# A change to a kernel

A Trainium2 kernel in raw Bass. Each change is traced through the code before it is run; then its result is given, and at the end why.

## The inputs

From the reference program:

~~~python
kernel_name = 'mk_gnn_resnorm_d2_gnn_r32_424d79'
~~~

The reference program's inputs, by name, type and shape:

~~~text
x: float32 [3125, 128]
src: int32 [100000]
dst: int32 [100000]
edge_type_9: int32 [100000]
L0_gnn_W_msg: float32 [128, 128]
L0_gnn_b_msg: float32 [128]
L0_gnn_edge_embed: float32 [9, 128]
L0_gnn_W_ih: float32 [384, 128]
L0_gnn_W_hh: float32 [384, 128]
L0_gnn_b_ih: float32 [384]
L0_gnn_b_hh: float32 [384]
L1_gnn_w_self1: float32 [128, 256]
L1_gnn_w_neigh1: float32 [128, 256]
L1_gnn_b1: float32 [256]
L1_gnn_w_self2: float32 [256, 128]
L1_gnn_w_neigh2: float32 [256, 128]
L1_gnn_b2: float32 [128]
~~~

## The kernel

This version passes the check below. Parts that the changes do not touch are left out, as marked.

~~~python
import concourse.bass as bass
from concourse import mybir
from contextlib import ExitStack
N, E, F, H2, NTYPE = 3125, 100000, 128, 256, 9
P = 128
TILES = -(-N // P)
LAST = N - (TILES - 1) * P
LASTW = 64
DW = (TILES - 1) * P + LASTW
CHUNKS = -(-E // P)
FULL = E // P
TAIL = E - FULL * P
U = 6
V = U // 2
SHARES = ((0, 1, 2), (3, 4, 5), (6, 7))
LEAST = len(SHARES)
assert CHUNKS < 1 << 10 and -(-CHUNKS // U) < 1 << 8 and TILES * -(-CHUNKS // U) < 1 << 12
LAG = 3
DIVIDE = -(-(1 << 16) // U)
assert all(n * DIVIDE >> 16 == n // U for n in range(CHUNKS + U)) and (CHUNKS + U) * DIVIDE < 1 << 24
CP = CHUNKS + LEAST * U
DIGITS, GROUPS, BITS = 8, 3, 3
MAIN = GROUPS * P
# ... lines 24 to 35 stand in the diff
    fp32, bf16, fp16 = mybir.dt.float32, mybir.dt.bfloat16, mybir.dt.float16
# ... lines 37 to 39 left out
    ds = bass.ds
    ctx = ExitStack()
    top = [nc.sbuf_base + (-nc.sbuf_base) % 32]
# ... lines 43 to 47 left out
    def place(region, name, shape, dt):
        t = nc.alloc_sbuf_tensor_at(name, shape, dt, offset=region[0])
        region[0] += nbytes(shape, dt)
        return t
    def region(size):
        at = top[0]
        top[0] += size + (-size) % 32
        return at
    def sb(name, shape, dt):
        return place(top, name, shape, dt)
    part_bytes = TILES * PARTS * F * 2
    AT_at = region(TILES * DW * 2)
    AT = place([AT_at], "AT", [P, TILES, DW], bf16)
    A_at, B_at, W_at = region(part_bytes), region(part_bytes), region(CP * NTYPE * 2 + TURNED * 4 + 64)
# ... lines 62 to 95 stand in the diff
    Cn = sb("Cn", [P, 4 * (NC + 1), NTYPE], fp32)
    c_stage = sb("c_stage", [P, 4, NTYPE], fp32)
    count = sb("count", [P, TILES, DIGITS], fp32)
    ident = sb("ident", [P, P], fp32)
    ones = sb("ones", [P, P], fp32)
    before = sb("before", [TILES, TILES], fp32)
# ... lines 102 to 105 left out
    shifted = sb("shifted", [1, 2 * 32], i32)
    entries = sb("entries", [1, 32], i32)
    verdict = sb("verdict", [P, 1], fp32)
# ... lines 109 to 121 stand in the diff
    b1_s = sb("b1_s", [F, 2], fp32)
    b2_b = sb("b2_b", [P, F], fp32)
    stats = sb("stats", [P, 4, 6], fp32)
    meanvar = sb("meanvar", [P, 4, 2], fp32)
# ... lines 126 to 132 stand in the diff
    g_src = place(r, "g_src", [P, CP], i32)
    g_dst_i = place(r, "g_dst_i", [P, CP], i32)
# ... lines 135 to 139 left out
    g_sum = place(r, "g_sum", [P, 4 * (NC + 1), F], fp32)
    g_stage = place(r, "g_stage", [P, 4, F], fp32)
    assert r[0] <= A_at
    with ctx:
        PS = ctx.enter_context(nc.psum_tensor("PS", [P, 8, 512], fp32))
        sems = {}
        def sem(name):
# ... lines 147 to 159 stand in the diff
            lo = (entry & 1023).with_bounds(min_val=0, max_val=CHUNKS - 1)
            nb = ((entry >> 10) & 255).with_bounds(min_val=LEAST, max_val=-(-CHUNKS // U))
            st = (entry >> 18).with_bounds(min_val=0, max_val=TILES * -(-CHUNKS // U))
            return lo, nb, st
        def settle(eng, name):
            eng.sem_inc(sem(name), 1)
        def by_twos(q, start, end):
            return q.with_bounds(min_val=start, max_val=end - 2 + (end - start) % 2)
# ... lines 168 to 171 left out
        def general_rows(dve, v, general):
            def call(n):
                with dve.If(general):
# ... lines 175 to 182 left out
                    with dve.Fori(0, CHUNKS) as c:
                        dve.wait_ge(sem("g_used"), c + n * CHUNKS)
                        v.tensor_scalar(g_onehot[:, :], g_iota[:, :], g_dst[:, ds(c, 1)], None, ALU.is_equal).then_inc(sem("g_onehot_set"), 1)
                        if n == 0:
                            v.tensor_scalar(g_rows[:, 0:NTYPE], g_iota[:, 0:NTYPE], g_typ[:, ds(c, 1)], None, ALU.is_equal).then_inc(sem("g_types_set"), 1)
                        else:
                            v.tensor_copy(g_idx[:, :], g_src[:, ds(c, 1)]).then_inc(sem("g_idx_set"), 1)
                with dve.Else():
# ... lines 191 to 197 stand in the diff
            return is_general(eng)
        @block.sync
        def _(sp):
# ... lines 201 to 205 left out
            sp.dma_start(first_i[:, 0:FULL], dst_c[0:1, :].partition_broadcast(TILES)).then_inc(sem("ends_in"), 16)
            sp.dma_start(first_i[:, FULL:CHUNKS], dst_t[0:1, :].partition_broadcast(TILES)).then_inc(sem("ends_in"), 16)
# ... lines 208 to 218 stand in the diff
                for ti, m, t in ((g_dst_i, dst_c, dst_t), (g_src, src_c, src_t), (g_typ_i, typ_c, typ_t)):
                    sp.dma_start(ti[:, 0:FULL], m).then_inc(sem("g_edges_in"), 16)
# ... lines 221 to 240 stand in the diff
                    at, tile_rows = dram[ds(q * 512, LASTW), :], sl[0:LASTW, 0:F]
                else:
                    at = dram[ds(q * 512, 512), :].rearrange("(t p) f -> p t f", p=P)
                    tile_rows = sl[:, :].rearrange("p (t f) -> p t f", f=F)
                to, of = (at, tile_rows) if store else (tile_rows, at)
                sp.dma_start(to, of).then_inc(sem(name), 16)
# ... lines 247 to 288 left out
        def _(pool):
# ... lines 290 to 301 left out
            g.memset(ident[:, :], 0.0).then_inc(sem("filled"), 1)
# ... lines 303 to 305 left out
            g.affine_select(out=ident[:, :], in_=ident[:, :], compare_op=ALU.not_equal, fill=1.0,
                            base=0, pattern=[[-1, P]], channel_multiplier=1).then_inc(sem("consts"), 1)
# ... lines 308 to 313 stand in the diff
            with pool.Fori(1, TILES, 2) as t:
                t = by_twos(t, 1, TILES)
                for n in range(2):
                    if n == 0:
                        _, _, st = tile_entry(pool, t)
                        pool.wait_ge(sem("D_set"), st * 2)
                        tile_iota(t + 1, 0)
                    else:
# ... lines 322 to 334 stand in the diff
                g.memset(g_sum[:, TILES:, :], 0.0)
# ... lines 336 to 339 left out
            def gather(call, table_dram):
# ... lines 341 to 346 left out
                with pool.Else():
# ... lines 348 to 362 stand in the diff
                pool.wait_ge(sem("p1_x1_out"), 16 * (NC + 1))
            with pool.Else():
# ... lines 365 to 375 left out
        def _(dve):
# ... lines 377 to 416 left out
            dve.wait_ge(sem("edges_set"), 1)
# ... lines 418 to 424 stand in the diff
            def one_hots(c0, k, par, between_halves=lambda: None):
                for h in range(2):
# ... lines 427 to 429 left out
                    dve.wait_ge(sem("items_done"), k * U + V * (h + 1))
# ... lines 431 to 433 left out
                    for u in range(h * V, h * V + V):
                        v.tensor_scalar(S[:, u, :], iota_h[:, :], src_col[:, ds(c0 + u, 1)], src_w[:, ds(c0 + u, 1)],
                                        ALU.is_equal, ALU.mult).then_inc(sem("S_set"), 1)
            def edge_rows(t, par, between):
                lo, nb, st = tile_entry(dve, t)
                dve.wait_ge(sem("iota_t_set"), t + 1)
                for i in range(LEAST - 1):
                    one_hots(first_chunk(lo, i), st + i, par, lambda: between(i))
# ... lines 442 to 473 stand in the diff
            then(v.tensor_scalar(flag[:, 0:1], PS[0:1, 7, 0:1], float(E), None, ALU.not_equal))
            v.tensor_copy(flag_i[:, 0:1], flag[:, 0:1]).then_inc(sem("flag_set"), 1)
            general = is_general_after_flag(dve)
# ... lines 477 to 483 left out
            def inverse_degrees(q, w):
                if not isinstance(q, int) or q > 0:
                    dve.wait_ge(sem("p2_deg_sum"), q)
                    dve.wait_ge(sem("p2_low"), q - 1)
# ... lines 488 to 514 stand in the diff
                ins.then_inc(sem(f"{name}_norm"), 1)
                dve.wait_ge(sem(f"{name}_norm"), 3 * q + 1)
                dve.wait_ge(sem(done), q)
                settle(dve, "dve_settled")
                for n in range(k):
                    ins = v.bn_aggr(meanvar[0:rows, n, :], stats[0:rows, n, :])
                ins.then_inc(sem(f"{name}_norm"), 1)
                dve.wait_ge(sem(f"{name}_sd"), q + 1)
                v.reciprocal(rstd[0:rows, 0:k], sd[0:rows, 0:k]).then_inc(sem(f"{name}_norm"), 1)
                dve.wait_ge(sem(f"{name}_norm"), 3 * q + 3)
                for n in range(k):
# ... lines 526 to 534 stand in the diff
            dve.wait_ge(sem("p1_low"), NC + 1)
# ... lines 536 to 593 left out
        def _(pe):
            mm = nc.tensor.matmul
# ... lines 596 to 598 left out
            mm(PS[0:1, 6, 32:32 + TILES], tcol[:, 5:6], ident[0:TILES, 0:TILES], start=True, stop=True)
            mm(PS[0:1, 6, 64:64 + TILES], tcol[:, 5:6], before[:, :], start=True, stop=True).then_inc(sem("table_rows"), 1)
# ... lines 601 to 612 stand in the diff
                        pe.wait_ge(sem("S_set"), k * U + (u + 1))
                        if u % V == 0:
                            pe.wait_ge(sem("D_set"), k * 2 + (u // V + 1))
# ... lines 616 to 622 stand in the diff
                    pe.wait_ge(sem("packedT_in"), t)
                for g in range(GROUPS + 1):
                    ins = nc.tensor.transpose(PS[:, 4, g * P:(g + 1) * P], packed[:, g * P:(g + 1) * P], ident[:, :])
# ... lines 626 to 653 stand in the diff
                    per = 4 * F // width * width if n else 512
# ... lines 655 to 676 left out
            def agg_staged(name, q, w, bank=0):
                pe.wait_ge(sem(f"{name}_sum_staged"), q + 1)
                for n in range(-(-w // P)):
                    rows = min(P, w - n * P)
                    ins = nc.tensor.transpose(PS[:, bank, n * P:n * P + rows], g_stage[0:rows, n, :], ident[0:rows, 0:rows])
                ins.then_inc(sem(f"{name}_agg"), 1)
            def agg_share(name, parts, q, w, share):
                with pe.If(general):
                    if share == 2:
                        agg_staged(name, q, w)
# ... lines 687 to 693 stand in the diff
                    if share == 2:
                        ins.then_inc(sem(f"{name}_agg"), 1)
                pe.nop()
            def turn_types(name, q, w):
                pe.wait_ge(sem(f"{name}_types_staged"), q + 1)
                for n in range(-(-w // P)):
# ... lines 700 to 750 stand in the diff
                with pe.Else():
                    for j in range(j0, j1):
# ... lines 753 to 775 stand in the diff
            def chunk_inputs(q, w):
                bank = 2 if isinstance(q, int) and q == 0 else 1
# ... lines 778 to 812 left out
            pe.wait_ge(sem("p1_low"), NC + 1)
# ... lines 814 to 887 left out
        def _(act):
            a = nc.scalar
            def packed_out(t, par):
                act.wait_ge(sem("tiles_summed"), t + 1)
# ... lines 892 to 894 left out
            def packedT_in(t):
                act.wait_ge(sem("turned"), t + 1)
                act.wait_ge(sem("digits_taken"), t * DIGITS)
                a.activation(packedT[:, :], PS[:, 4, :], ACT.Copy).then_inc(sem("packedT_in"), 1)
            def store_digits(t, w, some=range(DIGITS)):
                for f in some:
                    act.wait_ge(sem("digits_taken"), t * DIGITS + f + 1)
                    at, n = plane(f)
# ... lines 903 to 908 stand in the diff
                    for share in SHARES:
                        store_digits(t - LAG, P, share)
                if not isinstance(t, int) or t >= 1:
                    packed_out(t - 1, par)
# ... lines 913 to 930 stand in the diff
            packedT_in(TILES - 1)
            store_digits(TILES - 1, LASTW)
            general = is_general_after_flag(act)
# ... lines 934 to 950 left out
            def sqrt_var(name, q, rows, k):
                act.wait_ge(sem(f"{name}_norm"), 3 * q + 2)
                a.activation(sd[0:rows, 0:k], meanvar[0:rows, 0:k, 1:2].rearrange("p t a -> p (t a)"), ACT.Sqrt, bias=eps[0:rows, :]).then_inc(sem(f"{name}_sd"), 1)
            def high_parts(name, target, full, rest, q, last):
                rows, k = (LASTW, 1) if last else (P, 4)
                if last:
                    act.wait_ge(sem("x1p_zeroed" if name == "p1" else "xp_zeroed"), 1)
                a.activation(target[0:rows, ds(4 * q, k), 0, :], full[0:rows, 0:k * F].rearrange("p (t f) -> p t f", f=F), ACT.Copy).then_inc(sem(f"{name}_hi"), 1)
                act.wait_ge(sem(f"{name}_rest"), q + 1)
                a.activation(target[0:rows, ds(4 * q, k), 1, :], rest[0:rows, 0:k * F].rearrange("p (t f) -> p t f", f=F), ACT.Copy).then_inc(sem(f"{name}_mid"), 1)
            def stage_types(name, q):
                a.activation(c_stage[:, :, :], Cn[:, ds(4 * q, 4), :], ACT.Copy).then_inc(sem(f"{name}_types_staged"), 1)
            def stage_sums(name, q):
                settle(act, "act_settled")
                with act.If(general):
# ... lines 966 to 1006 stand in the diff
                act.wait_ge(sem("p2_x1T"), q + 1)
                act.wait_ge(sem("p2_h_sum"), 2 * q)
                a.activation(slot[3][:, 0:w], PS[:, 2 if isinstance(q, int) and q == 0 else 1, 0:w], ACT.Copy).then_inc(sem("p2_x1c"), 1)
# ... lines 1010 to 1064 left out
~~~

## The check

Each version is built for the chip and then run in the instruction-level simulator with its race detector on. The run must end, and the outputs must be finite and agree with the reference within bounds. A version can fail by a data race, a semaphore race, a deadlock, NaN or inf, wrong values, a read of memory that it has not written, or a refusal by the build. The simulator fills memory that was never written with NaN and refuses most reads of bytes that still belong to an earlier tile.

## Change 1, to the kernel above

~~~diff
--- before.py
+++ after.py
@@ -24,12 +24,16 @@
 assert DIGITS * BITS <= 24 and DIGITS * GROUPS == TILES - 1
 SPAN = MAIN + (LAST + -LAST % 4)
 TURNED = MAIN + P
-PLANES = TURNED + (DIGITS - 1) * MAIN
+RING = 4
+PLANES = TURNED + (RING - 1) * MAIN
 PAD_DST = 4000
 CENTER = N // 2
 NC = TILES // 4
 PARTS = 3
-CUTS = {"early": (0, 14, 22, TILES), "p1": (0, 7, 12, TILES), "p2": (0, 9, 18, TILES)}
+CUTS = (0, 9, 18, TILES)
+EARLY = 4
+EARLY_BANKS = (2, 3, 5, 6)
+EARLY_CUTS = (0, 7, 13, 19, TILES)
 SCRATCH = 2048
 def graph_kernel(nc, x, xT, dst_c, dst_t, src_c, src_t, typ_c, typ_t, wmsgT, bmsg, embed, wihT, whhT,
                  bgate, wself1, wneigh1, b1, wself2, wneigh2, b2, x1_dram, y_dram, res_dram, out):
@@ -62,34 +66,35 @@
     r = [A_at]
     digits = place(r, "digits", [P, PLANES], i32)
     packedT = place(r, "packedT", [P, TURNED], i32)
+    S = place(r, "S", [P, U, SPAN], bf16)
     D = place(r, "D", [P, U, P], bf16)
-    bmsg_b, emb_s = (place(r, n, [NTYPE, F], fp32) for n in ("bmsg_b", "emb_s"))
+    dst2 = place(r, "dst2", [P, CP, 2], fp16)
     assert r[0] <= A_at + part_bytes
-    r = [A_at]
+    sums_at = A_at + part_bytes - 5 * 2048
+    assert all(sums_at + 2048 * (q - 1) >= A_at + 4 * PARTS * F * 2 * q for q in range(1, 6))
+    sums = [place([sums_at + 2048 * n], f"sums_{n + 1}", [P, 512], fp32) for n in range(5)]
+    late_x = {n: place([at], f"x_{n}", [P, 512], fp32) for n, at in ((1, sums_at - 2048), (3, sums_at + 2048), (5, B_at))}
+    r = [AT_at]
     raw_dst, raw_src, raw_typ = (place(r, n, [P, CP], i32) for n in ("raw_dst", "raw_src", "raw_typ"))
     first_i = place(r, "first_i", [TILES, CHUNKS], i32)
     last_i = place(r, "last_i", [TILES, CHUNKS], i32)
-    r = [AT_at]
     src_high = place(r, "src_high", [P, CP], i32)
     src_low = place(r, "src_low", [P, CP], i32)
     src_digit = place(r, "src_digit", [P, CP], i32)
     typ_h = place(r, "typ_h", [P, CP], fp16)
     passed = place(r, "passed", [TILES, CHUNKS], bf16)
-    r = [B_at]
-    dst2 = place(r, "dst2", [P, CP, 2], fp16)
-    src_col = place(r, "src_col", [P, CP], fp32)
-    src_w = place(r, "src_w", [P, CP], fp32)
-    S = place(r, "S", [P, U, SPAN], bf16)
-    assert r[0] <= B_at + part_bytes
+    bmsg_b, emb_s = (place(r, n, [NTYPE, F], fp32) for n in ("bmsg_b", "emb_s"))
+    xstage = place(r, "xstage", [P, TILES, F], fp32)
     r = [W_at]
     T = place(r, "T", [P, NTYPE, CP], bf16)
     packed = place(r, "packed", [P, TURNED], fp32)
     x1p = place([A_at], "x1p", [P, TILES, PARTS, F], bf16)
     xp = place([B_at], "xp", [P, TILES, PARTS, F], bf16)
-    xstage = place([W_at], "xstage", [P, TILES, F], fp32)
     slot = [place([W_at + 2048 * k], f"slot{k}", [P, 512], fp32) for k in range(8)]
     assert W_at + 8 * 2048 <= top[0]
+    iota_at = top[0]
     iota_h = sb("iota_h", [P, SPAN], fp16)
+    sums.append(place([iota_at], "sums_6", [P, LASTW], fp32))
     tile_off = sb("tile_off", [P, TILES + 1], fp32)
     iota_t = sb("iota_t", [P, 2, P], fp16)
     zero = sb("zero", [P, P], bf16)
@@ -109,13 +114,19 @@
     flag = sb("flag", [1, 4], fp32)
     flag_i = sb("flag_i", [1, 4], i32)
     ideg = sb("ideg", [P, TILES], fp32)
-    wmsg_s = sb("wmsg_s", [F, F], fp32)
-    wih_s = sb("wih_s", [F, 3, F], fp32)
-    whh_s = sb("whh_s", [F, 3, F], fp32)
-    ws1 = sb("ws1", [F, 2, F], fp32)
-    wn1 = sb("wn1", [F, 2, F], fp32)
-    ws2 = sb("ws2", [F, 2, F], fp32)
-    wn2 = sb("wn2", [F, 2, F], fp32)
+    Z_at = region(15 * F * 4)
+    r = [Z_at]
+    wmsg_s = place(r, "wmsg_s", [F, F], fp32)
+    wih_s = place(r, "wih_s", [F, 3, F], fp32)
+    whh_s = place(r, "whh_s", [F, 3, F], fp32)
+    ws1 = place(r, "ws1", [F, 2, F], fp32)
+    wn1 = place(r, "wn1", [F, 2, F], fp32)
+    ws2 = place(r, "ws2", [F, 2, F], fp32)
+    wn2 = place(r, "wn2", [F, 2, F], fp32)
+    r = [Z_at]
+    src_col = place(r, "src_col", [P, CP], fp32)
+    src_w = place(r, "src_w", [P, CP], fp32)
+    assert r[0] <= Z_at + 15 * F * 4
     emb_b = sb("emb_b", [NTYPE, F], fp32)
     gate_b = sb("gate_b", [F, 6], fp32)
     rz_b = sb("rz_b", [F, 2], fp32)
@@ -126,7 +137,7 @@
     sd = sb("sd", [P, 4], fp32)
     rstd = sb("rstd", [P, 4], fp32)
     eps = sb("eps", [P, 1], fp32)
-    print('TOP', top[0], nc.sbuf_usable_end)
+    assert top[0] <= nc.sbuf_usable_end, (top[0], nc.sbuf_usable_end)
     r = [AT_at]
     g_iota = place(r, "g_iota", [P, TILES * P], fp32)
     g_onehot = place(r, "g_onehot", [P, TILES * P], fp32)
@@ -147,13 +158,14 @@
             if name not in sems:
                 sems[name] = ctx.enter_context(nc.semaphore(name))
             return sems[name]
-        weights = [(wmsg_s[:, :], wmsgT), (wih_s[:, :, :], wihT.rearrange("k (g m) -> k g m", g=3)),
+        matrices = [(wmsg_s[:, :], wmsgT), (wih_s[:, :, :], wihT.rearrange("k (g m) -> k g m", g=3)),
                    (whh_s[:, :, :], whhT.rearrange("k (g m) -> k g m", g=3)),
                    (ws1[:, :, :], wself1.rearrange("k (g m) -> k g m", g=2)),
                    (wn1[:, :, :], wneigh1.rearrange("k (g m) -> k g m", g=2)),
                    (ws2[:, :, :], wself2.rearrange("(g k) m -> k g m", g=2)),
                    (wn2[:, :, :], wneigh2.rearrange("(g k) m -> k g m", g=2)),
-                   (emb_s[:, :], embed), (bmsg_b[:, :], bmsg.partition_broadcast(NTYPE)),
+                   ]
+        weights = [(emb_s[:, :], embed), (bmsg_b[:, :], bmsg.partition_broadcast(NTYPE)),
                    (gate_b[:, :], bgate), (b1_s[:, :], b1), (b2_b[:, :], b2.partition_broadcast(P))]
         def tile_entry(eng, t):
             entry = eng.value_load(entries[0:1, ds(t, 1)], min_val=0, max_val=(1 << 30) - 1)
@@ -191,7 +203,14 @@
                     dve.nop()
             return call
         def plane(f):
-            return (TURNED + (f - 1) * MAIN, MAIN) if f else (0, TURNED)
+            at = f % RING
+            return (TURNED + (at - 1) * MAIN if at else 0, MAIN if f else TURNED)
+        def s_at(q):
+            return sums[q - 1] if q else slot[0]
+        def x_at(q):
+            return late_x[q] if q % 2 else slot[2]
+        def sizes(q):
+            return (512, P, 4) if q < NC else (LASTW, LASTW, 1)
         block = ctx.enter_context(nc.Block())
         def is_general_after_flag(eng):
             eng.wait_ge(sem("flag_set"), 1)
@@ -208,11 +227,13 @@
             sp.dma_start(last_i[:, 0:FULL], dst_c[P - 1:P, :].partition_broadcast(TILES)).then_inc(sem("ends_in"), 16)
             for to, of in weights:
                 sp.dma_start(to, of).then_inc(sem("weights_in"), 16)
-            sp.wait_ge(sem("tiles_summed"), TILES)
             for c in range(NC):
                 sp.dma_start(xstage[:, 4 * c:4 * c + 4, :],
                              x[512 * c:512 * c + 512, :].rearrange("(t p) f -> p t f", p=P)).then_inc(sem(f"x_in{c}"), 16)
             sp.dma_start(xstage[0:LAST, TILES - 1, :], x[(TILES - 1) * P:N, :]).then_inc(sem(f"x_in{NC}"), 16)
+            sp.wait_ge(sem("tiles_summed"), TILES)
+            for to, of in matrices:
+                sp.dma_start(to, of).then_inc(sem("matrices_in"), 16)
             general = is_general_after_flag(sp)
             with sp.If(general):
                 sp.wait_ge(sem("g_pads_set"), 1)
@@ -221,20 +242,30 @@
                     sp.dma_start(ti[0:TAIL, FULL:FULL + 1], t).then_inc(sem("g_edges_in"), 16)
             with sp.Else():
                 sp.nop()
-            def pass1(q, w, cols, rows):
-                if not isinstance(q, int) or q > 0:
-                    sp.wait_ge(sem("p1_y"), q)
-                sp.dma_start(slot[2][:, 0:cols], xT[:, ds(q * 512, cols)]).then_inc(sem("p1_xT_in"), 16)
+            def x_load(q):
+                if q == 1:
+                    sp.wait_ge(sem("digits_stored"), (TILES + 1) * DIGITS)
+                elif q == 3:
+                    sp.wait_ge(sem("p1_m_sum"), 3)
+                elif q == 5:
+                    sp.wait_ge(sem("late_out"), 2)
+                elif q:
+                    sp.wait_ge(sem("p1_y"), q - 1)
+                cols = min(512, N - q * 512)
+                sp.dma_start(x_at(q)[:, 0:cols], xT[:, q * 512:q * 512 + cols]).then_inc(sem(f"p1_xT_in{q % 2}"), 16)
+            def x1_store(q):
                 sp.wait_ge(sem("p1_x1"), q + 1)
-                if rows == P:
-                    sp.dma_start(x1_dram[ds(q * 512, 512), :].rearrange("(t p) f -> p t f", p=P),
-                                 slot[5][:, :].rearrange("p (t f) -> p t f", f=F)).then_inc(sem("p1_x1_out"), 16)
+                if q < NC:
+                    sp.dma_start(x1_dram[q * 512:q * 512 + 512, :].rearrange("(t p) f -> p t f", p=P),
+                                 slot[6][:, :].rearrange("p (t f) -> p t f", f=F)).then_inc(sem("p1_x1_out"), 16)
                 else:
-                    sp.dma_start(x1_dram[ds(q * 512, LASTW), :], slot[5][0:LASTW, 0:F]).then_inc(sem("p1_x1_out"), 16)
-            sp.wait_ge(sem("x_split"), NC + 1)
-            with sp.Fori(0, NC) as q:
-                pass1(q, 512, 512, P)
-            pass1(NC, LASTW, LAST, LASTW)
+                    sp.dma_start(x1_dram[q * 512:q * 512 + LASTW, :], slot[6][0:LASTW, 0:F]).then_inc(sem("p1_x1_out"), 16)
+            x_load(0)
+            x_load(1)
+            for q in range(NC + 1):
+                if q + 2 <= NC:
+                    x_load(q + 2)
+                x1_store(q)
             sp.wait_ge(sem("p1_x1_out"), 16 * (NC + 1))
             def rows_dma(dram, sl, q, last, store, name):
                 if last:
@@ -308,6 +339,7 @@
             def tile_iota(t, par):
                 g.tensor_tensor(iota_t[:, par, :], iota_h[:, 0:P], tile_off[:, ds(t, 1)].to_broadcast([P, P]), ALU.add).then_inc(sem("iota_t_set"), 1)
             g.memset(packed[:, SPAN:], 0.0)
+            g.memset(xp[:, TILES - 1, :, :], 0.0).then_inc(sem("xp_zeroed"), 1)
             tile_iota(0, 0)
             tile_iota(1, 1)
             pool.wait_ge(sem("entries_set"), 1)
@@ -322,13 +354,9 @@
                         _, _, st = tile_entry(pool, t + 1)
                         pool.wait_ge(sem("D_set"), st * 2)
                         tile_iota(t + 2, 1)
-            pool.wait_ge(sem("tiles_summed"), TILES)
-            g.memset(xp[:, TILES - 1, :, :], 0.0).then_inc(sem("xp_zeroed"), 1)
-            pool.wait_ge(sem("digits_stored"), (TILES + 1) * DIGITS)
-            g.memset(x1p[:, TILES - 1, :, :], 0.0).then_inc(sem("x1p_zeroed"), 1)
             general = is_general_after_flag(pool)
             with pool.If(general):
-                pool.wait_ge(sem("early_sums"), 1)
+                pool.wait_ge(sem("early_agg"), EARLY + 1)
                 g.memset(g_dst_i[:, FULL:CP], PAD_DST)
                 g.memset(g_src[:, FULL:CP], 0)
                 g.memset(g_typ_i[:, FULL:CP], 0)
@@ -348,15 +376,19 @@
                     pool.nop()
             def low_parts(name, target, q, last):
                 rows, k = (LASTW, 1) if last else (P, 4)
-                full = slot[5 if name == "p1" else 4][0:rows, 0:k * F].rearrange("p (t f) -> p t f", f=F)
-                rest = slot[6 if name == "p1" else 7][0:rows, 0:k * F].rearrange("p (t f) -> p t f", f=F)
+                full = slot[6 if name == "p1" else 4][0:rows, 0:k * F].rearrange("p (t f) -> p t f", f=F)
+                rest = slot[0 if name == "p1" else 7][0:rows, 0:k * F].rearrange("p (t f) -> p t f", f=F)
                 hi, mid, low = (target[0:rows, ds(4 * q, k), n, :] for n in range(PARTS))
                 pool.wait_ge(sem(f"{name}_hi"), q + 1)
                 g.tensor_tensor(rest, full, hi, ALU.subtract).then_inc(sem(f"{name}_rest"), 1)
                 pool.wait_ge(sem(f"{name}_mid"), q + 1)
                 g.tensor_tensor(low, rest, mid, ALU.subtract).then_inc(sem(f"{name}_low"), 1)
             gather(1, x)
-            with pool.Fori(0, NC) as q:
+            with pool.Fori(0, NC - 2) as q:
+                low_parts("p1", x1p, q, False)
+            pool.wait_ge(sem("p1_m_sum"), NC)
+            g.memset(x1p[:, TILES - 1, :, :], 0.0).then_inc(sem("x1p_zeroed"), 1)
+            for q in (NC - 2, NC - 1):
                 low_parts("p1", x1p, q, False)
             low_parts("p1", x1p, NC, True)
             with pool.If(general):
@@ -418,7 +450,7 @@
             def take_digits(t, some):
                 dve.wait_ge(sem("packedT_in"), t + 1)
                 for f in some:
-                    dve.wait_ge(sem("digits_stored"), t * DIGITS + (f + 1))
+                    dve.wait_ge(sem("digits_stored"), t * DIGITS + (f + 1 + DIGITS - RING))
                     at, n = plane(f)
                     v.tensor_scalar(digits[:, at:at + n], packedT[:, 0:n], BITS * f, (1 << BITS) - 1, ALU.logical_shift_right,
                                     ALU.bitwise_and).then_inc(sem("digits_taken"), 1)
@@ -442,32 +474,36 @@
                 between(LEAST - 1)
                 with dve.Fori(LEAST - 1, nb) as i:
                     one_hots(first_chunk(lo, i), st + i, par)
-            for t in range(LAG):
-                edge_rows(t, t % 2, lambda i: None)
-            with dve.Fori(LAG, TILES, 2) as t:
-                t = by_twos(t, LAG, TILES)
-                for n in range(2):
-                    edge_rows(t + n, (LAG + n) % 2, lambda i: take_digits(t + n - LAG, SHARES[i]))
             def x_rest(c):
                 dve.wait_ge(sem("x_hi"), c + 1)
                 rows, k = (P, 4) if c < NC else (LAST, 1)
                 staged = xstage[0:rows, 4 * c:4 * c + k, :]
                 v.tensor_tensor(staged, staged, xp[0:rows, 4 * c:4 * c + k, 0, :], ALU.subtract).then_inc(sem("x_rest"), 1)
-            x_rest(0)
-            for c in range(NC + 1):
+            def x_low(c):
+                dve.wait_ge(sem("x_mid"), c + 1)
                 rows, k = (P, 4) if c < NC else (LAST, 1)
-                if c < NC:
-                    x_rest(c + 1)
-                else:
-                    dve.wait_ge(sem("xp_zeroed"), 1)
-                rest = xstage[0:rows, 4 * c:4 * c + k, :]
                 mid, low = (xp[0:rows, 4 * c:4 * c + k, n, :] for n in (1, 2))
-                dve.wait_ge(sem("x_rest"), c + 1)
-                v.tensor_copy(mid, rest).then_inc(sem("x_mid"), 1)
-                dve.wait_ge(sem("x_mid"), c + 1)
-                v.tensor_tensor(low, rest, mid, ALU.subtract).then_inc(sem("x_split"), 1)
-            for t in range(TILES - LAG, TILES):
-                take_digits(t, range(DIGITS))
+                v.tensor_tensor(low, xstage[0:rows, 4 * c:4 * c + k, :], mid, ALU.subtract).then_inc(sem("x_split"), 1)
+            def split_x(t, i):
+                for c in ((0, 1), (2, 3), (4, 5, NC))[i] if t else ():
+                    (x_rest if t == 1 else x_low)(c)
+            for t in range(LAG):
+                edge_rows(t, t % 2, lambda i: split_x(t, i))
+            with dve.Fori(LAG, TILES, 2) as t:
+                t = by_twos(t, LAG, TILES)
+                for n in range(2):
+                    edge_rows(t + n, (LAG + n) % 2, lambda i: take_digits(t + n - LAG, SHARES[i]))
+            def sum_out(q):
+                dve.wait_ge(sem("early_agg"), q + 1)
+                bank = EARLY_BANKS[q] if q < EARLY else 0
+                v.tensor_copy(s_at(q)[:, :], PS[:, bank, :]).then_inc(sem("sums_out"), 1)
+            take_digits(TILES - 3, range(DIGITS))
+            dve.wait_ge(sem("tiles_summed"), TILES)
+            for q in range(EARLY):
+                sum_out(q)
+            take_digits(TILES - 2, range(DIGITS))
+            take_digits(TILES - 1, range(DIGITS))
+            sum_out(EARLY)
             dve.wait_ge(sem("digits_stored"), (TILES + 1) * DIGITS)
             v.tensor_reduce(verdict[:, :], count[:, :, :], AX.XY, ALU.add).then_inc(sem("verdict_set"), 1)
             dve.wait_ge(sem("verdict_sum"), 1)
@@ -488,27 +524,36 @@
                 for n in range(-(-w // P)):
                     ins = v.tensor_copy(slot[7][:, n * P:(n + 1) * P], ideg[:, ds(4 * q + n, 1)].to_broadcast([P, P]))
                 ins.then_inc(sem("p2_deg_rows"), 1)
-            def pass1(q, w, last):
-                rows, k = (LASTW, 1) if last else (P, 4)
-                sT, mT, x_, rr, zz, tt, nn = (slot[n][:, 0:w] for n in range(7))
+            def message_copy(q):
+                w = sizes(q)[0]
                 dve.wait_ge(sem("p1_m_sum"), q + 1)
-                v.tensor_copy(mT, PS[:, 3, 0:w]).then_inc(sem("p1_m"), 1)
+                dve.wait_ge(sem("p1_gates"), q)
+                v.tensor_copy(slot[1][:, 0:w], PS[:, 3, 0:w]).then_inc(sem("p1_m"), 1)
+            def new_input(q):
+                w = sizes(q)[0]
+                rr, tt = slot[3][:, 0:w], slot[5][:, 0:w]
                 dve.wait_ge(sem("p1_gates"), q + 1)
                 dve.wait_ge(sem("p1_r"), q + 1)
-                dve.wait_ge(sem("p1_x1_out"), 16 * q)
-                dve.wait_ge(sem("p1_low"), q)
+                dve.wait_ge(sem("p1_y"), q)
                 v.scalar_tensor_tensor(out=tt, in0=PS[:, 7, 0:w], scalar=gate_b[:, 5:6], in1=rr, op0=ALU.add, op1=ALU.mult).then_inc(sem("p1_t"), 1)
                 dve.wait_ge(sem("p1_t"), 2 * q + 1)
                 v.tensor_tensor(tt, tt, PS[:, 6, 0:w], ALU.add).then_inc(sem("p1_t"), 1)
+            def residual_rows(q):
+                w = sizes(q)[0]
+                x_, nn, zz, tt = (n[:, 0:w] for n in (x_at(q), slot[3], slot[4], slot[5]))
                 dve.wait_ge(sem("p1_n"), q + 1)
-                v.tensor_tensor(rr, x_, nn, ALU.subtract).then_inc(sem("p1_e"), 1)
-                v.tensor_tensor(tt, x_, nn, ALU.add).then_inc(sem("p1_e"), 1)
+                v.tensor_tensor(tt, x_, nn, ALU.subtract).then_inc(sem("p1_e"), 1)
                 dve.wait_ge(sem("p1_e"), 3 * q + 1)
-                v.tensor_tensor(zz, zz, rr, ALU.mult).then_inc(sem("p1_e"), 1)
+                v.tensor_tensor(nn, x_, nn, ALU.add).then_inc(sem("p1_e"), 1)
+                v.tensor_tensor(zz, zz, tt, ALU.mult).then_inc(sem("p1_e"), 1)
                 dve.wait_ge(sem("p1_e"), 3 * q + 3)
-                v.tensor_tensor(zz, zz, tt, ALU.add).then_inc(sem("p1_y"), 1)
+                v.tensor_tensor(zz, zz, nn, ALU.add).then_inc(sem("p1_y"), 1)
+            def pass1_norm(q):
+                _, rows, k = sizes(q)
                 dve.wait_ge(sem("p1_yT"), q + 1)
-                norm("p1", q, rows, k, lambda n: PS[0:rows, 3, n * F:(n + 1) * F], slot[5], "p1_x1")
+                dve.wait_ge(sem("p1_x1_out"), 16 * q)
+                dve.wait_ge(sem("p1_low"), q)
+                norm("p1", q, rows, k, lambda n: PS[0:rows, 0, n * F:(n + 1) * F], slot[6], "p1_x1")
             def norm(name, q, rows, k, row_of, to, done, par=None):
                 for n in range(k):
                     ins = v.bn_stats(stats[0:rows, n, :], row_of(n))
@@ -526,9 +571,15 @@
                     ins = v.tensor_scalar(to[0:rows, n * F:(n + 1) * F], row_of(n), meanvar[0:rows, n, 0:1],
                                           rstd[0:rows, n:n + 1], ALU.subtract, ALU.mult)
                 ins.then_inc(sem(done), 1)
-            with dve.Fori(0, NC) as q:
-                pass1(q, 512, False)
-            pass1(NC, LASTW, True)
+            message_copy(0)
+            for q in range(NC + 1):
+                new_input(q)
+                if q < NC:
+                    message_copy(q + 1)
+                if q:
+                    pass1_norm(q - 1)
+                residual_rows(q)
+            pass1_norm(NC)
             inverse_degrees(0, 512)
             dve.wait_ge(sem("p1_x1"), NC + 1)
             dve.wait_ge(sem("p1_hi"), NC + 1)
@@ -601,12 +652,28 @@
             mm(PS[:, 7, 0:16], zero[:, :], zero[:, 0:16], start=True, stop=True).then_inc(sem("items_done"), U)
             zeros = zero[:, 0:1].to_broadcast([P, 512])
             zeros_b = zero[:, 0:1].to_broadcast([P, SPAN + NTYPE])
+            def early_sum(q, j0, j1):
+                pe.wait_ge(sem("digits_stored"), (4 * q + 5) * DIGITS)
+                if j0 == 0:
+                    pe.wait_ge(sem("x_split"), NC + 1)
+                bank = EARLY_BANKS[q] if q < EARLY else 0
+                for j in range(j0, j1):
+                    for s in range(PARTS):
+                        ins = mm(PS[:, bank, :], xp[:, j, s, :], AT[:, j, q * 512:q * 512 + 512],
+                                 start=(j == 0 and s == 0), stop=(j == TILES - 1 and s == PARTS - 1))
+                if j1 == TILES:
+                    ins.then_inc(sem("early_agg"), 1)
+            def early_piece(t, n):
+                q, r = divmod(t - LAG - 4, 4)
+                if 0 <= q < EARLY:
+                    j0, j1 = EARLY_CUTS[r:r + 2]
+                    early_sum(q, j0 + (j1 - j0) * n // LEAST, j0 + (j1 - j0) * (n + 1) // LEAST)
             def count_tile(t, par):
                 lo, nb, st = tile_entry(pe, t)
-                if not isinstance(t, int) or t >= 2:
+                if t >= 2:
                     pe.wait_ge(sem("packed_out"), t - 1)
                 mm(PS[:, par, 0:SPAN + NTYPE], zero[:, :], zeros_b, start=True, stop=False)
-                with pe.Fori(0, nb) as i:
+                def batch(i):
                     k = st + i
                     c0 = first_chunk(lo, i)
                     for u in range(U):
@@ -616,7 +683,13 @@
                         rows = D[:, u, :]
                         mm(PS[:, par, 0:SPAN], rows, S[:, u, :], start=False, stop=False)
                         mm(PS[:, par, SPAN:SPAN + NTYPE], rows, T[:, :, ds(c0 + u, 1)].rearrange("p k a -> p (k a)"), start=False, stop=False).then_inc(sem("items_done"), 1)
+                for i in range(LEAST - 1):
+                    batch(i)
+                    early_piece(t, i)
+                with pe.Fori(LEAST - 1, nb) as i:
+                    batch(i)
                 mm(PS[:, par, 0:SPAN + NTYPE], zero[:, :], zeros_b, start=False, stop=True).then_inc(sem("tiles_summed"), 1)
+                early_piece(t, LEAST - 1)
             def turn_tile(t):
                 pe.wait_ge(sem("packed_out"), t + 1)
                 if not isinstance(t, int) or t > 0:
@@ -626,28 +699,15 @@
                 ins.then_inc(sem("turned"), 1)
             pe.wait_ge(sem("entries_set"), 1)
             count_tile(0, 0)
-            with pe.Fori(1, TILES, 2) as t:
-                t = by_twos(t, 1, TILES)
-                count_tile(t, 1)
+            for t in range(1, TILES):
+                count_tile(t, t % 2)
                 turn_tile(t - 1)
-                count_tile(t + 1, 0)
-                turn_tile(t)
-            def early_share(share):
-                for j in range(CUTS["early"][share], CUTS["early"][share + 1]):
-                    if j % 4 == 0:
-                        pe.wait_ge(sem("x_split"), j // 4 + 1)
-                    for s in range(PARTS):
-                        ins = mm(PS[:, 0, :], xp[:, j, s, :], AT[:, j, 0:512],
-                                 start=(j == 0 and s == 0), stop=(j == TILES - 1 and s == PARTS - 1))
-                return ins
             pe.wait_ge(sem("packed_out"), TILES)
-            pe.wait_ge(sem("digits_stored"), (4 + 1) * DIGITS)
-            early_share(0)
+            early_sum(EARLY, 0, 8)
             turn_tile(TILES - 1)
-            early_share(1)
+            early_sum(EARLY, 8, TILES)
             pe.wait_ge(sem("verdict_set"), 1)
             mm(PS[0:1, 7, 0:1], ones[:, 0:1], verdict[:, :], start=True, stop=True).then_inc(sem("verdict_sum"), 1)
-            early_share(2).then_inc(sem("early_sums"), 1)
             general = is_general_after_flag(pe)
             def general_sum(n, width):
                 with pe.If(general):
@@ -687,7 +747,7 @@
                     else:
                         pe.nop()
                 with pe.Else():
-                    for j in range(CUTS[name][share], CUTS[name][share + 1]):
+                    for j in range(CUTS[share], CUTS[share + 1]):
                         for s in range(PARTS):
                             ins = mm(PS[:, 0, 0:w], parts[:, j, s, :], AT[:, j, ds(q * 512, w)],
                                      start=(j == 0 and s == 0), stop=(j == TILES - 1 and s == PARTS - 1))
@@ -700,51 +760,76 @@
                     rows = min(P, w - n * P)
                     ins = nc.tensor.transpose(PS[0:NTYPE, 2, n * P:n * P + rows], c_stage[0:rows, n, :], ident[0:rows, 0:rows])
                 ins.then_inc(sem(f"{name}_typeT"), 1)
-            def messages(q, w):
-                pe.wait_ge(sem("p1_s"), q + 1)
+            def messages(q):
+                w = sizes(q)[0]
                 pe.wait_ge(sem("p1_c"), q + 1)
-                pe.wait_ge(sem("p1_x1"), q)
-                mm(PS[:, 3, 0:w], wmsg_s[:, :], slot[0][:, 0:w], start=True, stop=False)
+                if q >= 5:
+                    pe.wait_ge(sem("late_out"), 2)
+                if q:
+                    pe.wait_ge(sem("p1_m"), q)
+                mm(PS[:, 3, 0:w], wmsg_s[:, :], s_at(q)[:, 0:w], start=True, stop=False)
                 mm(PS[:, 3, 0:w], emb_b[:, :], slot[7][0:NTYPE, 0:w], start=False, stop=True).then_inc(sem("p1_m_sum"), 1)
-            def gates(q, w):
+            def gates(q):
+                w = sizes(q)[0]
                 pe.wait_ge(sem("p1_m"), q + 1)
-                pe.wait_ge(sem("p1_xT_in"), 16 * (q + 1))
-                m, x_ = slot[1][:, 0:w], slot[2][:, 0:w]
+                pe.wait_ge(sem(f"p1_xT_in{q % 2}"), 16 * (q // 2 + 1))
+                if q:
+                    pe.wait_ge(sem("p1_z"), q)
+                    pe.wait_ge(sem("p1_t"), 2 * q)
+                m, x_ = slot[1][:, 0:w], x_at(q)[:, 0:w]
                 for g in range(2):
                     mm(PS[:, 4 + g, 0:w], wih_s[:, g, :], m, start=True, stop=False)
                     mm(PS[:, 4 + g, 0:w], whh_s[:, g, :], x_, start=False, stop=True)
                 mm(PS[:, 7, 0:w], whh_s[:, 2, :], x_, start=True, stop=True)
                 mm(PS[:, 6, 0:w], wih_s[:, 2, :], m, start=True, stop=True).then_inc(sem("p1_gates"), 1)
-            def rows_back(q, w):
+            def rows_back(q):
+                w = sizes(q)[0]
                 pe.wait_ge(sem("p1_y"), q + 1)
+                pe.wait_ge(sem("p1_x1"), q)
                 for n in range(-(-w // P)):
                     rows = min(P, w - n * P)
-                    ins = nc.tensor.transpose(PS[0:rows, 3, n * P:(n + 1) * P], slot[4][:, n * P:n * P + rows], ident[:, :])
+                    ins = nc.tensor.transpose(PS[0:rows, 0, n * P:(n + 1) * P], slot[4][:, n * P:n * P + rows], ident[:, :])
                 ins.then_inc(sem("p1_yT"), 1)
+            def late_sum(q, j0, j1):
+                w = sizes(q)[0]
+                if q == NC - 1 and j0 == 0:
+                    pe.wait_ge(sem("late_out"), 1)
+                with pe.If(general):
+                    if j1 == TILES:
+                        pe.sem_inc(sem("late_agg"), 1)
+                    else:
+                        pe.nop()
+                with pe.Else():
+                    for j in range(j0, j1):
+                        for s in range(PARTS):
+                            ins = mm(PS[:, 1, 0:w], xp[:, j, s, :], AT[:, j, q * 512:q * 512 + w],
+                                     start=(j == 0 and s == 0), stop=(j == TILES - 1 and s == PARTS - 1))
+                    if j1 == TILES:
+                        ins.then_inc(sem("late_agg"), 1)
+                pe.nop()
             def agg(name, parts, q, w, between):
-                if name == "p1":
-                    pe.wait_ge(sem("p1_s"), q)
-                elif not isinstance(q, int) or q > 1:
+                if not isinstance(q, int) or q > 1:
                     pe.wait_ge(sem("p2_n"), q)
                 for share in range(3):
                     agg_share(name, parts, q, w, share)
                     between[share]()
             pe.wait_ge(sem("digits_stored"), (TILES + 1) * DIGITS)
             pe.wait_ge(sem("types_ready"), 1)
-            turn_types("p1", 0, 512)
+            pe.wait_ge(sem("sums_out"), EARLY + 1)
             with pe.If(general):
-                agg_staged("p1", 0, 512)
+                for q in range(NC + 1):
+                    w = sizes(q)[0]
+                    if q >= 2:
+                        pe.wait_ge(sem("g_filled"), q - 1)
+                    for n in range(-(-w // P)):
+                        rows = min(P, w - n * P)
+                        ins = nc.tensor.transpose(PS[:, q % 2, n * P:n * P + rows], g_sum[0:rows, 4 * q + n, :], ident[0:rows, 0:rows])
+                    ins.then_inc(sem("g_turned"), 1)
+                pe.wait_ge(sem("g_filled"), NC + 1)
             with pe.Else():
-                mm(PS[:, 1, 0:16], zero[:, :], zero[:, 0:16], start=True, stop=True).then_inc(sem("p1_agg"), 1)
-            pe.nop()
-            def p1_step(q, w, wprev):
-                agg("p1", xp, q, w, [lambda: messages(q - 1, wprev), lambda: gates(q - 1, wprev),
-                                     lambda: rows_back(q - 1, wprev)])
-                pe.wait_ge(sem("p1_c"), q)
-                turn_types("p1", q, w)
-            with pe.Fori(1, NC) as q:
-                p1_step(q, 512, 512)
+                pe.nop()
             def p2_first(j0, j1):
+                pe.wait_ge(sem("late_out"), 2)
                 pe.wait_ge(sem("p1_low"), -(-j1 // 4))
                 with pe.If(general):
                     pe.nop()
@@ -753,23 +838,29 @@
                         for s in range(PARTS):
                             mm(PS[:, 1, :], x1p[:, j, s, :], AT[:, j, 0:512], start=(j == 0 and s == 0), stop=False)
                 pe.nop()
-            def messages_first():
-                p2_first(0, 5)
-                messages(NC - 1, 512)
-                p2_first(5, 6)
-            def gates_first():
-                gates(NC - 1, 512)
-                p2_first(6, 13)
-            agg("p1", xp, NC, LASTW, [messages_first, gates_first, lambda: None])
-            pe.wait_ge(sem("p1_c"), NC)
-            turn_types("p1", NC, LASTW)
-            rows_back(NC - 1, 512)
-            p2_first(13, 18)
-            messages(NC, LASTW)
-            p2_first(18, 19)
-            gates(NC, LASTW)
-            p2_first(19, 20)
-            rows_back(NC, LASTW)
+            fills = {0: (lambda: late_sum(NC, 0, TILES), lambda: late_sum(NC - 1, 0, 4)),
+                     1: (lambda: late_sum(NC - 1, 4, 9), lambda: late_sum(NC - 1, 9, 13)),
+                     2: (lambda: late_sum(NC - 1, 13, 18), lambda: late_sum(NC - 1, 18, 22)),
+                     3: (lambda: late_sum(NC - 1, 22, TILES), lambda: p2_first(0, 4)),
+                     4: (lambda: p2_first(4, 8), lambda: p2_first(8, 10)),
+                     5: (lambda: p2_first(10, 12), lambda: p2_first(12, 15)),
+                     6: (lambda: p2_first(15, 18), lambda: p2_first(18, 20))}
+            pe.wait_ge(sem("matrices_in"), 16 * len(matrices))
+            turn_types("p1", 0, 512)
+            pe.wait_ge(sem("p1_c"), 1)
+            turn_types("p1", 1, 512)
+            messages(0)
+            gates(0)
+            for q in range(NC + 1):
+                fills[q][0]()
+                if q < NC:
+                    messages(q + 1)
+                if q + 2 <= NC:
+                    turn_types("p1", q + 2, sizes(q + 2)[0])
+                fills[q][1]()
+                if q < NC:
+                    gates(q + 1)
+                rows_back(q)
             p2_first(20, TILES - 1)
             pe.wait_ge(sem("p1_done"), 1)
             general_sum(2, F)
@@ -903,6 +994,12 @@
                     a.activation(AT[:, f:f + n // P * DIGITS - DIGITS + 1:DIGITS, ds(t * P, w)],
                                  digits[:, at:at + n].rearrange("p (g m) -> p g m", m=P)[:, :, 0:w], ACT.Copy,
                                  accum_out=count[:, ds(t, 1), f:f + 1].rearrange("p a b -> p (a b)")).then_inc(sem("digits_stored"), 1)
+            for c in range(NC + 1):
+                rows, k = (P, 4) if c < NC else (LAST, 1)
+                act.wait_ge(sem(f"x_in{c}"), 16)
+                if c == NC:
+                    act.wait_ge(sem("xp_zeroed"), 1)
+                a.activation(xp[0:rows, 4 * c:4 * c + k, 0, :], xstage[0:rows, 4 * c:4 * c + k, :], ACT.Copy).then_inc(sem("x_hi"), 1)
             act.sem_inc(sem("digits_stored"), DIGITS)
             def tile_steps(t, par):
                 if not isinstance(t, int) or t >= LAG:
@@ -913,18 +1010,18 @@
                 if not isinstance(t, int) or t >= 2:
                     packedT_in(t - 2)
             for t in range(LAG):
+                if t == 2:
+                    for c in range(NC + 1):
+                        rows, k = (P, 4) if c < NC else (LAST, 1)
+                        act.wait_ge(sem("x_rest"), c + 1)
+                        a.activation(xp[0:rows, 4 * c:4 * c + k, 1, :], xstage[0:rows, 4 * c:4 * c + k, :], ACT.Copy).then_inc(sem("x_mid"), 1)
                 tile_steps(t, (t - 1) % 2)
+            act.wait_ge(sem("x_split"), NC + 1)
             with act.Fori(LAG, TILES, 2) as t:
                 t = by_twos(t, LAG, TILES)
                 for n in range(2):
                     tile_steps(t + n, n)
             packed_out(TILES - 1, (TILES - 1) % 2)
-            for c in range(NC + 1):
-                rows, k = (P, 4) if c < NC else (LAST, 1)
-                act.wait_ge(sem(f"x_in{c}"), 16)
-                if c == NC:
-                    act.wait_ge(sem("xp_zeroed"), 1)
-                a.activation(xp[0:rows, 4 * c:4 * c + k, 0, :], xstage[0:rows, 4 * c:4 * c + k, :], ACT.Copy).then_inc(sem("x_hi"), 1)
             store_digits(TILES - 3, P)
             packedT_in(TILES - 2)
             store_digits(TILES - 2, P)
@@ -966,41 +1063,57 @@
                     a.activation(g_stage[:, :, :], g_sum[:, ds(4 * q, 4), :], ACT.Copy).then_inc(sem(f"{name}_sum_staged"), 1)
                 with act.Else():
                     act.nop()
-            def sums_out(q, w):
-                act.wait_ge(sem("p1_agg"), q + 1)
+            def types_out(q):
+                w = sizes(q)[0]
+                act.wait_ge(sem("p1_typeT"), q + 1)
                 act.wait_ge(sem("p1_m_sum"), q)
-                a.activation(slot[0][:, 0:w], PS[:, 0, 0:w], ACT.Copy).then_inc(sem("p1_s"), 1)
-                act.wait_ge(sem("p1_typeT"), q + 1)
-                if not isinstance(q, int) or q < NC:
-                    stage_sums("p1", q + 1)
-                    stage_types("p1", q + 1)
                 a.activation(slot[7][0:NTYPE, 0:w], PS[0:NTYPE, 2, 0:w], ACT.Copy).then_inc(sem("p1_c"), 1)
-            def gate_functions(q, w):
+            def late_out(n, q):
+                w = sizes(q)[0]
+                act.wait_ge(sem("late_agg"), n)
+                with act.If(general):
+                    act.sem_inc(sem("late_out"), 1)
+                with act.Else():
+                    a.activation(s_at(q)[:, 0:w], PS[:, 1, 0:w], ACT.Copy).then_inc(sem("late_out"), 1)
+            def gate_functions(q):
+                w = sizes(q)[0]
                 act.wait_ge(sem("p1_gates"), q + 1)
                 act.wait_ge(sem("p1_y"), q)
                 a.activation(slot[3][:, 0:w], PS[:, 4, 0:w], ACT.Sigmoid, bias=rz_b[:, 0:1]).then_inc(sem("p1_r"), 1)
                 act.wait_ge(sem("p1_yT"), q)
-                a.activation(slot[4][:, 0:w], PS[:, 5, 0:w], ACT.Sigmoid, bias=rz_b[:, 1:2])
+                a.activation(slot[4][:, 0:w], PS[:, 5, 0:w], ACT.Sigmoid, bias=rz_b[:, 1:2]).then_inc(sem("p1_z"), 1)
                 act.wait_ge(sem("p1_t"), 2 * q + 2)
-                act.wait_ge(sem("p1_low"), q)
-                a.activation(slot[6][:, 0:w], slot[5][:, 0:w], ACT.Tanh, bias=gate_b[:, 2:3]).then_inc(sem("p1_n"), 1)
-            def normed(q, last):
-                sqrt_var("p1", q, LASTW if last else P, 1 if last else 4)
+                a.activation(slot[3][:, 0:w], slot[5][:, 0:w], ACT.Tanh, bias=gate_b[:, 2:3]).then_inc(sem("p1_n"), 1)
+            def normed(q):
+                _, rows, k = sizes(q)
+                sqrt_var("p1", q, rows, k)
                 act.wait_ge(sem("p1_x1"), q + 1)
-                high_parts("p1", x1p, slot[5], slot[6], q, last)
-            act.wait_ge(sem("x_split"), NC + 1)
-            stage_sums("p1", 0)
+                high_parts("p1", x1p, slot[6], slot[0], q, q == NC)
+            with act.If(general):
+                for q in range(NC + 1):
+                    w = sizes(q)[0]
+                    act.wait_ge(sem("g_turned"), q + 1)
+                    a.activation(s_at(q)[:, 0:w], PS[:, q % 2, 0:w], ACT.Copy).then_inc(sem("g_filled"), 1)
+            with act.Else():
+                act.nop()
             stage_types("p1", 0)
-            sums_out(0, 512)
-            with act.Fori(1, NC) as q:
-                gate_functions(q - 1, 512)
-                sums_out(q, 512)
-                normed(q - 1, False)
-            gate_functions(NC - 1, 512)
-            sums_out(NC, LASTW)
-            normed(NC - 1, False)
-            gate_functions(NC, LASTW)
-            normed(NC, True)
+            types_out(0)
+            stage_types("p1", 1)
+            types_out(1)
+            stage_types("p1", 2)
+            for q in range(NC + 1):
+                gate_functions(q)
+                if q == 0:
+                    late_out(1, NC)
+                if q == 3:
+                    late_out(2, NC - 1)
+                if q + 2 <= NC:
+                    types_out(q + 2)
+                if q + 3 <= NC:
+                    stage_types("p1", q + 3)
+                if q:
+                    normed(q - 1)
+            normed(NC)
             act.wait_ge(sem("p1_done"), 1)
             general_out(2)
             def inputs_out(q, w):
~~~

### Trace

1. Diff in order.
 - Constants: RING=4, so PLANES=512+3*384=1664. CUTS and EARLY_* are redefined.
 - Layout: S and dst2 move to A. raw_*, bmsg_b, emb_s and xstage move to AT. sums_1..5 sit in A, late_x in A and B, sums_6 over iota_h, and src_col/src_w under the matrices.
 - Helpers: plane, s_at, x_at, sizes.
 - SP: x loads come early, matrices after tiles_summed, x_load/x1_store are unrolled.
 - Pool: xp memset comes early, x1p memset is mid-pass, slots change.
 - DVE: digit ring, x split during counting, sum_out, reordered pass 1.
 - PE: early sums in banks 2,3,5,6,0; late sums in bank 1; new pass 1 loop.
 - ACT: x_hi/x_mid come early, late_out is new, pass 1 is reordered.

2. Space. A: digits 6656, packedT to 8704, S to 13984, D to 15520, dst2 to 18720, against 19200. sums_at is A+8960; for q=5, 17152>=15360. src_col+src_w take 6400 of 7680. The matrices only change name of region, and sums_6 adds nothing to `top`. The space asserts hold.

3. Digit ring. Does a plane get overwritten before it is stored? `take_digits` waits for t*8+f+5, and ACT pre-increments by 8. For t=0, f=3 needs 8, present; f=4 needs 9, the store of digit 0, which shares slot 0. For t=1, f=0 needs 13, the store of digit 4. ACT stores share by share, needing only `digits_taken`, so no cycle forms.

4. x split. ACT copies hi after `x_in{c}`, and for c=6 after `xp_zeroed`. DVE does `x_rest` in tile 1; ACT reaches its mid loop after packed_out(0); DVE does `x_low` in tile 2 after `x_mid`. PE's count_tile(2) needs packed_out 1, already given. xstage spans AT offsets 29664..42464; the first store_digits follows `act.wait_ge(sem("x_split"), NC + 1)`. The lines that consume emb_s and bmsg_b are left out, so their timing against that store cannot be settled.

5. Early sums. For q=0, t=7..10, PE waits for `digits_stored` 40, meaning tiles 0..3; ACT stores tile 3 in tile_steps(6). For q=3, t=19..22 waits for 136, tiles 12..15, and tile 15 is stored in tile_steps(18). Sum 4 uses bank 0 after `packed_out` 25 and waits for 168, tiles 16..19. sum_out copies after `tiles_summed` 25, so T, S, D and dst2 under slot0 and sums_1..4 have been consumed.

6. matrices cover src_col/src_w. DVE's reads of these precede S_set, then PE, then tiles_summed 25, which SP waits for. PE waits for `matrices_in`. x_load(0) to slot2 follows the same wait; x_load(1), over packedT, waits for all digits stored.

7. Pass 1, trip 0. turn_types(0), p1_c 1, turn_types(1), messages(0) to bank 3, gates(0) to 4..7 after p1_m 1. late_sum(6) goes to bank 1, messages(1) needs p1_c 2, and types_out(1) needs turn_types(1) and m_sum 1. late_sum(5,0,4) waits for late_out 1, which ACT gives after gate_functions(0). That needs new_input(0), which needs gates 1. This advances.

8. Trip 3. x_load(3) waited for m_sum 3, so sums_2 had been read. late_sum(5) completes in `fills[3][0]`, late_out 2 follows gate_functions(3), and x_load(5) then overwrites the start of xp after its readers. Alternate loads on one semaphore are separated by gates(q), so no two are in flight together.

9. Last trips. Pool waits for m_sum 6 before the x1p memset at 18432..19200, over sums_5 (17152..19200). messages(5) needs late_out 2 and p1_c 6, and none of these needs low 5. fills[5][1] needs low 4, fills[6] low 5, which normed(4) and the pool supply. rows_back(6) waits for y 7 and p1_x1 6. No deadlock appears.

10. x1p against sums. Normed group 2 covers 6144..9216: x_1 and sums_1 have been read. Group 3 covers 9216..12288: x_3 was last read in residual_rows(3), before its norm. Groups 4 and 5 cover sums_3..5 after messages(5). These close. The DVE residual chain waits on p1_e 3q+1 and 3q+3; gates(q+1) waits on p1_z and p1_t before reusing banks 4..7.

11. sums_6 at iota_at: [P,64] fp32 is 256 bytes, exactly `iota_h[:, 0:P]` in fp16. Writer: ACT's `late_out(1, NC)`. Readers of iota_h: DVE's one_hots, ordered by S_set through PE; and the pool's `tile_iota`. Is every pool read ordered before ACT's write?

12. The pool loop is `Fori(1, TILES, 2)`, t=1,3,..,23, issuing tile_iota(t+1) and tile_iota(t+2). At t=23 the second is tile_iota(25, 1), making `iota_t_set` 26. DVE waits for `iota_t_set` t+1, at most 25 at t=24. So no printed wait meets the 26th increment. Tile 25 does not exist; this call is a surplus read of iota_h.

13. Could a later pool instruction carry the order? Previously the pool then waited for tiles_summed and did the xp memset with `xp_zeroed`, which ACT and DVE awaited; that memset now precedes the loop. After the loop come is_general_after_flag (a wait on flag_set), the general branch, gather(1)'s ordinary branch, and low_parts(0), which waits for `p1_hi` 1. ACT gives p1_hi in normed(0), after late_out(1) in its own order. No pool increment between tile_iota(25) and the write reaches ACT, PE or DVE in the printed lines.

14. The pool's start bound, `D_set` st*2, orders it after DVE but not before ACT. late_out waits for late_agg 1, from late_sum(6), and no wait on that chain asks for more than `iota_t_set` 25. In time the read is probably far earlier, so values would be right, but nothing orders it. The Trainium skill's overview states that engines run in parallel and synchronise only through semaphores. tile_iota(25)'s own output, iota_t, is never read, so no data dependence hides the order.

15. Weighing. Space, the digit ring, the waits of pass 1 and the PSUM banks hold. The fault that remains is the write of sums_6 over iota_h against the pool's unawaited last tile_iota. It stands on every schedule for a detector that goes by ordering, while deadlock and wrong values have no found cause. The unseen consumer of emb_s is a smaller doubt. The forecast is a data race.

Verdict before the run: it fails with a data race (chance of passing: 24 in 100).

### Result

The version failed with a data race.

~~~text
RaceCondition: Single-core race (core 0)
WRITE(sums_6_89) without proper synchronization with prior op READ(iota_h_88) which is Pool instruction #47, but this WRITE is only synchronized with Pool instructions through #46.
Prior Instruction I-400 :  PL TensorTensor out=[dt.float16@iota_t_91_set+128:[[256, 128], [1, 128]]] in=[dt.float16@iota_h_88_set:[[440, 128], [1, 128]], dt.float32@tile_off_90_set:R[Pool_tmp_405][[26, 128], [0, 128]]] op=AluOpType.add  update:S[iota_t_set]++1
Current Instruction I-13431 : ACT Activation out=[dt.float32@sums_6_89_set:[[64, 128], [1, 64]]] in=[dt.float32@PS_set+512:[[4096, 128], [1, 64]], 0, 1, 0] func=ActivationFunctionType.Copy  update:S[late_out]++1
~~~

## Trying a fix

Steps 11 to 14 found it: READ(iota_h_88), Pool #47, is tile_iota(25, 1), the 26th iota_t_set increment. WRITE(sums_6_89) is late_out(1, NC), synchronized only through #46. The fix tried lets ACT await TILES + 1, here before the general fill too, which writes the same bytes.

~~~diff
--- before.py
+++ after.py
@@ -1090,4 +1090,5 @@
                 act.wait_ge(sem("p1_x1"), q + 1)
                 high_parts("p1", x1p, slot[6], slot[0], q, q == NC)
+            act.wait_ge(sem("iota_t_set"), TILES + 1)
             with act.If(general):
                 for q in range(NC + 1):
~~~

Two calls before the loop and 24 inside it make exactly 26 increments, so TILES + 1 covers the surplus read and is reachable. The pool's loop needs only D_set from counting, none of which waits for ACT past this line, so no cycle appears. No space is added. The remaining risk is a second race that this first message hid, in the reused slots or left-out lines; the printed waits show none. Chance of passing: 77 in 100.

The patched version passed the check.

The pass confirms that one ACT wait for 26 orders `sums_6`'s writer after the surplus `tile_iota`; it was not run on a chip. The patch cures the race and keeps the whole change. It stands before `late_out`, so `stage_types("p1", 0)` and the first `gate_functions` wait too, somewhat earlier than the ordinary branch needs. The pass does not show that the general fill needed the wait: any order through `gather` rests on left-out lines.

## Why change 1 failed

The message shows the missing order, and the Trainium skill's overview gives the rule: engines synchronise only through semaphores. Before the change nothing lay over `iota_h`, so the surplus read needed no order against any later writer.

Only the checker objects; on a chip, by the printed code, the late read can spoil only `iota_t[:, 1, :]` for a tile that nothing consumes, and ACT's write lands whole either way (not run).

The trace in hindsight. Steps 11 and 12 decide it: the 256-byte overlay and the 26th increment against a largest wait of 25. Step 14 already notes that the surplus tile's output "is never read", which is why no wrong value was to be expected. Step 13 rests partly on left-out lines in `gather` and limits itself to printed ones; the message confirms it. The doubt in step 4 about the consumer of `emb_s` against the first digit store is settled for the simulator, since the patched version adds only a wait that comes after that store and passes. The same pass supports steps 3 and 5 to 10, which found no cycle or bank conflict, but says nothing further about a chip.

To carry over. When a new tile is laid over a buffer, check that the new writer is ordered after each reader's last read. A wait that counts that read's increment gives the order, and so does any other chain of waits that leads from the read to the writer. A prefetching loop may make one surplus last read that no consumer awaits, here the 26th `tile_iota`.
